# A change to a kernel

A Trainium2 kernel in raw Bass. Each change is traced through the code before it is run; then its result is given, and at the end why.

## The inputs

From the reference program:

~~~python
kernel_name = 'mk_conv_attn_hybrid_d2_conv_nhwc768_r4_8cf580'
~~~

The reference program's inputs, by name, type and shape:

~~~text
x: float32 [4, 16, 16, 192]
L0_conv_in_proj_w: float32 [192, 192]
L0_conv_conv_w: float32 [96, 1, 3, 3]
L0_conv_conv_b: float32 [96]
L0_conv_x_proj_w: float32 [4, 44, 96]
L0_conv_dt_projs_w: float32 [4, 96, 12]
L0_conv_dt_projs_b: float32 [4, 96]
L0_conv_A_logs: float32 [384, 16]
L0_conv_Ds: float32 [384]
L0_conv_out_norm_g: float32 [96]
L0_conv_out_norm_b: float32 [96]
L0_conv_out_proj_w: float32 [192, 96]
L1_attn_w_qkv: float32 [576, 192]
L1_attn_b_qkv: float32 [576]
L1_attn_w_proj: float32 [192, 192]
L1_attn_b_proj: float32 [192]
L1_attn_projection: float32 [64, 16]
L1_ffn_Wq: float32 [192, 192]
L1_ffn_bq: float32 [192]
L1_ffn_Wk: float32 [192, 192]
L1_ffn_bk: float32 [192]
L1_ffn_Wv: float32 [192, 192]
L1_ffn_bv: float32 [192]
L1_ffn_Wr: float32 [192, 12]
L1_ffn_br: float32 [12]
L1_ffn_Wo: float32 [192, 192]
L1_ffn_bo: float32 [192]
L1_ffn_ln_g: float32 [192]
L1_ffn_ln_b: float32 [192]
~~~

## The kernel

This version passes the check below. Parts that the changes do not touch are left out, as marked.

~~~python
from contextlib import ExitStack
import concourse.bass as bass
from concourse import mybir
F32 = mybir.dt.float32
BF16 = mybir.dt.bfloat16
ALU = mybir.AluOpType
ACT = mybir.ActivationFunctionType
AX_X = mybir.AxisListType.X
P = 128
IMAGES, SIDE, CH = 4, 16, 192
L = SIDE * SIDE
HALVES = 2
IMG = IMAGES // HALVES
TOK = IMG * L
TILES = TOK // P
CK = CH // 2
DI, NS, RANK, DIRS = 96, 16, 12, 4
GRP = P // NS
UNITS = DI // GRP
CHUNK = 32
CHUNKS = DI // CHUNK
PER_CHUNK = CHUNK // GRP
XROWS = RANK + 2 * NS
GN_SIZE = CH // 32
HEADS, HD, FEAT, TOPK = 12, 16, 64, 6
HPC = CK // HD
PAIRS = HEADS // 2
KERNEL_EPS = 0.001
RING = 3
SLOTS = 3
STATE_SLOTS = 4
# ... lines 32 to 38 stand in the diff
BESIDE_SECOND = 60
ADD_Y = 3
ACC_ROWS = IMG * (SIDE + 2) - 2
SCANS = HALVES * DIRS
SLOT_COUNT = SCANS * UNITS
FINAL_RING = 8
ATTN_STEPS = (["yT", "yn", "gT", "o", "tn", "tT", "q0", "q1", "q2", "kv00", "kv01", "kv10", "kv11", "cx", "at", "aT",
               "p", "un", "hT", "lg", "cr"])
FFN_STEPS = ["wq", "wk", "wv", "fq", "fk", "fv"] + [f"h{j}" for j in range(TOPK + 2)] + ["cT", "fo", "rn"]
WEIGHT_STEPS = (["w_out", "w_pbd"] + [f"w_qk{i}{rc}{c}" for i in range(2) for rc in range(2) for c in range(2)]
                + ["w_v", "w_proj", "w_f0", "w_f1", "w_f2"])
PE_COST = {"q0": 2.4, "q1": 2.4, "q2": 2.4, "kv00": 2.3, "kv01": 2.3, "kv10": 2.3, "kv11": 2.3, "cx": 3, "at": 3.5, "wq": 2, "wk": 2,
           "wv": 2, "fq": 2.4, "fk": 2.4, "fv": 2, "o": 3, "p": 3, "lg": 4, "h0": 3, "h1": 3.5, "h2": 3.5, "h3": 3.5, "h4": 3.5, "h5": 3.5}
PE_COST_ELSE = 1.5
NO_PRODUCT = {"yn", "tn", "un", "rn", "conv0", "conv1", "silu"}
def side_work():
    beside = [[] for _ in range(SLOT_COUNT)]
    for at, step in ((1, "xh"), (3, "conv0"), (4, "conv1"), (6, "silu"), (8, "z")):
        beside[at].append((step, 1))
    for i, step in enumerate(WEIGHT_STEPS):
        beside[12 + 2 * i].append((step, 0))
    order = [(step, n) for step in ATTN_STEPS + FFN_STEPS for n in (0, 1)]
    first = DIRS * UNITS + 5
    with_costs = [PE_COST.get(step, PE_COST_ELSE) for step, _ in order[:BESIDE_SECOND]]
    done = 0.0
    for u in range(first, SLOT_COUNT):
        while order and done < sum(with_costs) * (u + 1 - first) / (SLOT_COUNT - first) - 1e-6:
            done += PE_COST.get(order[0][0], PE_COST_ELSE)
            beside[u].append(order.pop(0))
    attn = [(step, n) for step in ATTN_STEPS for n in (2, 3)]
    rest = []
    while attn:
        rest += attn[:2] + order[:1]
        attn, order = attn[2:], order[1:]
    rest += order + [(step, n) for step in FFN_STEPS for n in (2, 3)]
    return beside, rest
def products(step, n):
    if step in NO_PRODUCT:
        return []
    if step in WEIGHT_STEPS:
        return [step]
    if step[0] == "h" and step[1:].isdigit():
# ... lines 81 to 97 stand in the diff
    plan, held = {}, [0] * FINAL_RING
    for i, name in enumerate(names):
        at = i % RING if i < early else (i - early) % FINAL_RING
        plan[name] = (i, at, held[at])
        held[at] += 1
    return plan
def hybrid_kernel(nc, x, in_proj_w, conv_w, conv_b, x_proj_w, dt_w, dt_b, A_logs, Ds, norm_g, norm_b, out_proj_w,
                  w_qkv, b_qkv, w_proj, b_proj, projection, Wq, bq, Wk, bk, Wv, bv, Wr, br, Wo, bo, ln_g, ln_b, out):
    ring = ring_plan()
    x_d = x.rearrange("b h w c -> (b h w) c").rearrange("(t p) c -> p t c", p=P)
    out_d = out.rearrange("b h w c -> (b h w) c").rearrange("(t p) c -> p t c", p=P)
    with ExitStack() as ctx:
        ctx.enter_context(nc.allow_non_contiguous_dma(reason="small parameter vectors"))
        def sb(name, shape, dt=F32):
            return ctx.enter_context(nc.sbuf_tensor(name, shape, dt))
        def shared(name, *tenants):
            def words(shape, dt):
                n = 1
                for d in shape[1:]:
                    n *= d
                return n * (2 if dt == BF16 else 4) // 4
            room = sb(name, [P, max(sum(words(*t) for t in tenant) for tenant in tenants)])
            views = []
            for tenant in tenants:
                at = 0
                for shape, dt in tenant:
                    ap = room[0:shape[0], at:at + words(shape, dt)]
                    at += words(shape, dt)
# ... lines 126 to 131 left out
                    views.append(ap)
# ... lines 133 to 160 left out
        a_log = sb("a_log", [P, DIRS * UNITS])
        a_neg = sb("a_neg", [P, DIRS * UNITS])
# ... lines 163 to 175 left out
        inw, xpw, dtw, alog, ze, tn = shared("room_h", [([DI, 2, CH], F32), ([XROWS, DIRS, DI], F32), ([DI, DIRS, RANK], F32),
                                                        ([DIRS * UNITS, P], F32)], [([P, TILES, DI], F32)],
# ... lines 178 to 196 left out
        step2 = sb("step2", [DI, 2, TOK])
        hi = sb("hi", [DI, 2, TOK], BF16)
        mid = sb("mid", [DI, 2, TOK], BF16)
        lo = sb("lo", [DI, 2, TOK], BF16)
# ... lines 201 to 205 left out
        fq.append(xs_room[:, 0, 0, :].rearrange("p (c l) -> p c l", c=2))
# ... lines 207 to 244 left out
        S = {n: sem("s_" + n) for n in (
            "w_in w_xp w_alog w_small w_gb w_qkv w_proj w_ffn w_wo w_bo zeroed const const2 ones ident filled repl small neg_a "
            "gn_turned gn_stats gn_dev gn_var gn_eps gn_rsqrt gn_bias xn padded z_kept gate_e gate_s conv conv_e xs0 xs "
            "a_exp sp_t sp_s sp_l sp_max sp_in sp_exp sp_ln step hi rest mid lo stack bc_step bc_inp decay drive state outp y_mm y_ev y_part "
# ... lines 249 to 257 left out
        beside, rest = side_work()
        def fetched(eng, name):
            eng.wait_ge(S["filled"], ring[name][0] + 1)
        def reuse(eng, name):
            _, at, held = ring[name]
            if held:
                eng.wait_ge(free[at], held)
# ... lines 265 to 272 left out
        def _(sp):
            for h in range(HALVES):
                sp.dma_start(x_tok[:, h * TILES:(h + 1) * TILES, :], x_d[:, h * TILES:(h + 1) * TILES, :]).then_inc(S["x"][h], 16)
            sp.dma_start(inw[:], in_proj_w.rearrange("(o p) c -> p o c", p=DI)).then_inc(S["w_in"], 16)
            sp.dma_start(xpw[:], x_proj_w.rearrange("k r c -> r k c")).then_inc(S["w_xp"], 16)
            sp.dma_start(dtw[:], dt_w.rearrange("k c r -> c k r")).then_inc(S["w_xp"], 16)
            sp.dma_start(alog[:], A_logs.rearrange("(g c) n -> g (c n)", c=GRP)).then_inc(S["w_alog"], 16)
            sp.dma_start(cw[:], conv_w.rearrange("c a y x -> c (a y x)")).then_inc(S["w_small"], 16)
            sp.dma_start(cb[:, 0:1], conv_b.rearrange("(c a) -> c a", a=1)).then_inc(S["w_small"], 16)
            sp.dma_start(dtb[:], dt_b.rearrange("k c -> c k")).then_inc(S["w_small"], 16)
            sp.dma_start(dsk[:], Ds.rearrange("(k c) -> c k", c=DI)).then_inc(S["w_small"], 16)
            sp.dma_start(opw[:], out_proj_w.rearrange("(o p) c -> p o c", p=CK)).then_inc(S["w_in"], 16)
            for i, v in enumerate((norm_g, norm_b)):
                sp.dma_start(gb[:, i, 0:DI], v.rearrange("(a c) -> a c", a=1).to_broadcast([P, DI])).then_inc(S["w_gb"], 16)
            for i, v in enumerate((ln_g, ln_b)):
                sp.dma_start(gb[:, 2 + i, :], v.rearrange("(a c) -> a c", a=1).to_broadcast([P, CH])).then_inc(S["w_gb"], 16)
            sp.dma_start(qkvw[:, :, 0:CH], w_qkv.rearrange("(o p) c -> p o c", p=CK)).then_inc(S["w_qkv"], 16)
            sp.dma_start(qkvw[:, :, CH], b_qkv.rearrange("(o p) -> p o", p=CK)).then_inc(S["w_qkv"], 16)
            sp.dma_start(proj[:], projection).then_inc(S["w_qkv"], 16)
            sp.dma_start(pjw[:, :, 0:CH], w_proj.rearrange("(o p) c -> p o c", p=CK)).then_inc(S["w_proj"], 16)
            sp.dma_start(pjw[:, :, CH], b_proj.rearrange("(o p) -> p o", p=CK)).then_inc(S["w_proj"], 16)
            for i, (w, b) in enumerate(((Wq, bq), (Wk, bk), (Wv, bv))):
                sp.dma_start(fw[:, i, :, :], w.rearrange("(o p) c -> p o c", p=CK)).then_inc(S["w_ffn"], 16)
                sp.dma_start(fT[:, i, :, CH], b.rearrange("(o p) -> p o", p=CK)).then_inc(S["w_ffn"], 16)
            sp.dma_start(wr[0:CK, :, :], Wr.rearrange("(o p) c -> p o c", p=CK)).then_inc(S["w_wo"], 16)
            sp.dma_start(wr[CK:CK + 1, 1, :], br.rearrange("(a c) -> a c", a=1)).then_inc(S["w_wo"], 16)
            sp.dma_start(wo[:], Wo.rearrange("(o p) c -> p o c", p=CK)).then_inc(S["w_wo"], 16)
            for i in range(IMG):
                sp.dma_start(wos[i][CK:CK + 1, :], bo.rearrange("(a c) -> a c", a=1)).then_inc(S["w_bo"], 16)
            for n in range(SCANS):
# ... lines 303 to 309 stand in the diff
            for n in range(IMAGES):
                h, b = n // IMG, n % IMG
                sp.wait_ge(S["fin"], n + 1)
                sp.dma_start(out_d[:, 2 * n:2 * n + 2, :], res[:, 2 * b:2 * b + 2, :]).then_inc(S["outd"][b], 16)
            for b in range(IMG):
                sp.wait_ge(S["outd"][b], 16 * HALVES)
        @block.gpsimd
        def _(pool):
            g = nc.gpsimd
            g.memset(ident[:], 0.0).then_inc(S["zeroed"], 1)
            g.memset(avg6[:], 1.0 / GN_SIZE).then_inc(S["zeroed"], 1)
            g.memset(pmask[:], 1.0).then_inc(S["zeroed"], 1)
            g.memset(band[:], 1.0).then_inc(S["zeroed"], 1)
            g.memset(spread[:], 0.0).then_inc(S["zeroed"], 1)
            g.memset(dmatch[:], 0.0).then_inc(S["zeroed"], 1)
            g.memset(tri[:], 1.0).then_inc(S["zeroed"], 1)
            pool.wait_ge(S["zeroed"], 7)
            g.affine_select(out=ident[:], in_=ident[:], pattern=[[-1, P]], compare_op=ALU.not_equal, fill=1.0,
                            base=0, channel_multiplier=1).then_inc(S["ident"], 1)
            avg = avg6[:].rearrange("p (g e) -> p g e", e=GN_SIZE)
            groups = CK // GN_SIZE
            at = NS * (DI - GRP)
# ... lines 332 to 335 left out
            g.affine_select(out=band[:], in_=band[:], pattern=[[-NS, 2 * DI - GRP]], compare_op=ALU.is_ge,
                            fill=0.0, base=at, channel_multiplier=1).then_inc(S["const"], 1)
# ... lines 338 to 342 left out
            g.affine_select(out=band[:], in_=band[:], pattern=[[NS, 2 * DI - GRP]], compare_op=ALU.is_ge,
                            fill=0.0, base=NS - 1 - at, channel_multiplier=-1).then_inc(S["const"], 1)
# ... lines 345 to 352 left out
            for part in range(3):
                g.affine_select(out=sel_s, in_=sel_s, pattern=[[-GRP, PER_CHUNK], [-1, GRP], [0, NS]],
                                compare_op=ALU.not_equal, fill=1.0, base=-CHUNK * part,
                                channel_multiplier=1).then_inc(S["const2"], 1)
                pool.wait_ge(S["const2"], part + 1)
# ... lines 358 to 360 left out
                g.affine_select(out=dmatch[:, 0:HD], in_=dmatch[:, 0:HD], pattern=[[-1, HD]], compare_op=ALU.not_equal,
                                fill=1.0, base=-HD * i, channel_multiplier=1).then_inc(S["const2"], 1)
                pool.wait_ge(S["const2"], 5 + i)
            for j in range(TOPK):
                g.memset(slot_no[:, j:j + 1], float(j)).then_inc(S["const2"], 1)
            def orders(h):
                pool.wait_ge(S["xs0"], IMG * (h + 1))
                grid = xs[:, h, 0, :].rearrange("p (b y x) -> p b x y", b=IMG, x=SIDE)
                rows = xs[:, h, 0, :].rearrange("p (b l) -> p b l", b=IMG)
                for b in range(IMG):
                    g.tensor_copy(xs[:, h, 1, b * L:(b + 1) * L].rearrange("p (x y) -> p x y", x=SIDE),
                                  grid[:, b, :, :]).then_inc(S["xs"], 1)
                g.tensor_copy(xs[:, h, 2, :].rearrange("p (b l) -> p b l", b=IMG), rows[:, :, ::-1]).then_inc(S["xs"], 1)
                for b in range(IMG):
                    g.tensor_copy(xs[:, h, 3, b * L:(b + 1) * L].rearrange("p (x y) -> p x y", x=SIDE),
                                  grid[:, b, ::-1, ::-1]).then_inc(S["xs"], 1)
            def series(n):
                pool.wait_ge(S["sp_exp"], n + 1)
                if n > 0:
                    pool.wait_ge(S["sp_max"], n)
# ... lines 381 to 392 stand in the diff
                    taken(pool, f"C{n}")
                pool.wait_ge(S["state"], u + 1)
                if u >= SLOTS:
                    pool.wait_ge(S["y_mm"], u - SLOTS + 1)
                g.tensor_tensor(outp[:, u % SLOTS, :], state[:, u % STATE_SLOTS, :], c_rep[:, n % 2, :],
                                ALU.mult).then_inc(S["outp"], 1)
            def side(step, n):
                h, b = n // IMG, n % IMG
                ts = slice(2 * b, 2 * b + 2)
                if step == "silu":
                    orders(n)
                for at, (tag, where) in enumerate((("y", "yT"), ("t", "o"), ("u", "p"), ("r", "fo"))):
                    if step == where:
                        inv_sqrt(rs[:, at, ts], mv[:, at, ts, 1], "eps_" + tag, n + 1, "rsqrt_" + tag)
                if step == "yn":
                    pool.wait_ge(S["norm_y"], 3 * (n + 1))
                    g.tensor_tensor(yn[:, ts, :], yn[:, ts, :], z[:, h, ts, :], ALU.mult).then_inc(S["gate"], 1)
                if step == "cr":
                    taken(pool, f"cr_{n}")
                    if n >= IMG:
                        pool.wait_ge(S["sel"], 4 * (n - 1))
                    for i in range(2):
                        for u, w in ((0, 1), (1, 2)):
                            g.tensor_scalar(hot[:, u, i, b, :], slot_no[:], col[:, 0, i, b:b + 1], col[:, w, i, b:b + 1],
                                            ALU.is_equal, ALU.mult).then_inc(S["hot"], 1)
                    pool.wait_ge(S["hot"], 4 * (n + 1))
                    if n >= IMG:
                        fetched(pool, f"wv_{n - IMG}")
                    for i in range(2):
                        g.tensor_tensor(sel_m[:, b, i, :, :], dmatch[:].unsqueeze(1).to_broadcast([CK, TOPK, 2 * HD]),
                                        hot[:, 0, i, b, :].unsqueeze(2).to_broadcast([CK, TOPK, 2 * HD]), ALU.mult).then_inc(S["sel"], 1)
                        g.tensor_tensor(sel_u[:, b, i, :, :], dmatch[:, 0:HD].unsqueeze(1).to_broadcast([CK, TOPK, HD]),
                                        hot[:, 1, i, b, :].unsqueeze(2).to_broadcast([CK, TOPK, HD]), ALU.mult).then_inc(S["sel"], 1)
                if step == "rn":
                    pool.wait_ge(S["norm_r"], 4 * (n + 1))
# ... lines 428 to 445 stand in the diff
            for item in rest:
                side(*item)
        @block.scalar
        def _(act):
            a = nc.scalar
            def evac(name, *copies):
                fetched(act, name)
                for dst, src in copies:
                    ins = a.copy(dst, src)
                ins.then_inc(freed(name), 1)
            a.preload_act_table_set("natural_log_exp_and_others")
            evac("w_in", (inT[:].rearrange("p a b -> p (a b)"), bank("w_in")[0:CK, 0:2 * CH]))
            src = bank("w_xp")[0:DI, 0:DIRS * XROWS].rearrange("p (k r) -> p k r", k=DIRS)
            evac("w_xp", *[(pre_w[:, k, DI + i * P:DI + (i + 1) * P].rearrange("p (c n) -> p c n", n=NS),
                            src[:, k, RANK + NS * i:RANK + NS * (i + 1)].unsqueeze(1).to_broadcast([DI, GRP, NS]))
                           for i in range(2) for k in range(DIRS)])
            evac("w_dt", (dtT[:].rearrange("p a b -> p (a b)"), bank("w_dt")[0:RANK, 0:DIRS * DI]))
            evac("w_fold", (pre_w[:, :, 0:DI], bank("w_fold")[0:DI, 0:DIRS * DI].rearrange("p (k c) -> p k c", k=DIRS)))
            taken(act, "w_alog")
            a.activation(a_neg[:], a_log[:], ACT.Exp).then_inc(S["a_exp"], 1)
# ... lines 466 to 473 left out
            def front(step, h):
# ... lines 475 to 480 left out
                if step == "z":
                    src = bank(f"z_{h}")[:, 0:TILES * DI].rearrange("p (t c) -> p t c", t=TILES)
                    fetched(act, f"z_{h}")
                    a.copy(z[:, h, :, :], src).then_inc(S["z_kept"], 1)
# ... lines 485 to 500 left out
                    a.activation(sg[:], sg[:], ACT.Exp, scale=-1.0).then_inc(S["conv_e"], 1)
            group_normed(0)
            act.wait_ge(S["const"], 8)
            front("xh", 0)
            front("silu", 0)
            group_normed(1)
            def weights(step):
                if step == "w_out":
                    evac("w_out", (outT[:], bank("w_out")[0:DI, 0:CH]))
                elif step[:4] == "w_qk":
                    i, rc, c = (int(d) for d in step[4:])
                    rows, n = CK + c, HPC * FEAT
                    dst = qw[0:rows, c, rc * n:(rc + 1) * n] if i == 0 else kvw[0:rows, c, rc, 0:n]
                    evac(step, (dst, bank(step)[0:rows, 0:n]))
                elif step in ("w_v", "w_proj"):
                    srcs = bank(step)[:, 0:2 * CH].rearrange("p (c o k) -> p c o k", c=2, o=2)
                    dsts = [kvw[0:CK + c, c, :, HPC * FEAT:] if step == "w_v" else
                            pjT[0:CK + c, c, :].rearrange("p (o k) -> p o k", o=2) for c in range(2)]
                    evac(step, *[(dsts[c], srcs[0:CK + c, c, :, :]) for c in range(2)])
                elif step[:3] == "w_f":
                    evac(step, (fT[:, int(step[3]), :, 0:CH], bank(step)[0:CK, 0:2 * CH].rearrange("p (o k) -> p o k", o=2)))
# ... lines 522 to 528 stand in the diff
                act.wait_ge(S["sp_in"], n + 1)
                if n > 0:
                    act.wait_ge(S["sp_s"], n)
                a.activation(spe[:], spl[:], ACT.Exp).then_inc(S["sp_exp"], 1)
                act.wait_ge(S["sp_exp"], n + 1)
                a.activation(spl[:], spe[:], ACT.Ln, bias=1.0).then_inc(S["sp_ln"], 1)
            def pre_bc(n, which):
                name, dst, gone = (f"B{n}", b_rep, "drive") if which == "B" else (f"C{n}", c_rep, "outp")
                fetched(act, name)
# ... lines 538 to 551 stand in the diff
                    act.wait_ge(S["state"], u - SLOTS + 1)
                at = u % (DIRS * UNITS)
                a.activation(decay[:, u % SLOTS, :, 1:L],
                             step_bc[u % 2][:, :].rearrange("p (b l) -> p b l", b=IMG)[:, :, 1:L],
                             ACT.Exp, scale=a_neg[:, at:at + 1]).then_inc(S["decay"], 1)
            def turned_probs(n, j):
                p, m = n % IMG, n // IMG * TOPK + j
                if m >= 2:
                    fetched(act, f"pv{n - IMG * (j < 2)}{(j - 2) % TOPK}")
                name = f"pt{n}{j}"
                evac(name, (probT[p][:, m % 2, :, :].rearrange("p a b -> p (a b)"), bank(name)[:, :]))
            def exp_scores(n, j):
                p, m = n % IMG, n // IMG * TOPK + j
                name = f"s{n}{j}"
                act.wait_ge(S["prob_bias"][p], m + 1)
                if m >= 2:
                    fetched(act, f"pt{n - IMG * (j < 2)}{(j - 2) % TOPK}")
                    act.wait_ge(S["prob_rec"][p], m - 1)
                for q in range(2):
                    a.activation(prob[p][:, m % 2, q, :], bank(name)[:, q * L:(q + 1) * L], ACT.Exp,
                                 bias=nmaxs[p][:, m % 2, q:q + 1], scale=HD ** -0.5,
                                 accum_out=psum_row[p][:, m % 2, q:q + 1]).then_inc(S["prob"][p] if q == 0 else freed(name), 1)
            def side(step, n):
# ... lines 575 to 593 left out
                elif step[:2] == "kv":
# ... lines 595 to 597 left out
                    a.copy(v1[:, t, j * HPC:(j + 1) * HPC, 0:HD],
                           bank(name)[:, HPC * FEAT:HPC * FEAT + CK].rearrange("p (h d) -> p h d", d=HD)).then_inc(freed(name), 1)
                elif step == "cx":
                    fetched(act, name)
                    src = bank(name)[:, 0:PAIRS * 2 * (HD + 1)].rearrange("p (i d) -> p i d", i=PAIRS)
                    a.copy(cbd[0:FEAT, b, :, 0:HD + 1], src[0:FEAT, :, 0:HD + 1]).then_inc(S["ctx_lo"], 1)
                    a.copy(cbd[FEAT:P, b, :, HD + 1:], src[FEAT:P, :, HD + 1:]).then_inc(freed(name), 1)
# ... lines 605 to 610 left out
                elif step == "wv":
                    src = bank(name)
                    if n == 0:
                        act.wait_ge(S["w_bo"], 16 * IMG)
                    evac(name, (wsv[p][0:CK, 0, :], src[0:CK, 0:CK]), (wsv[p][0:CK + 1, 1, :], src[0:CK + 1, CK:2 * CK]),
                         (wos[p][0:CK, :], src[0:CK, CH:2 * CH]))
                elif step in ("fq", "fk"):
                    dst = (fq if step == "fq" else fk)[p]
                    evac(name, (dst[:, 0, :], bank(name)[:, 0:L]), (dst[0:64, 1, :], bank(name)[0:64, L:2 * L]))
                elif step == "fv":
                    evac(name, (fv[p][:].rearrange("p a b -> p (a b)"), bank(name)[:, 0:2 * CK]))
                elif step[0] == "h":
                    j = int(step[1:])
                    if 0 < j <= TOPK:
                        turned_probs(n, j - 1)
                    if j < TOPK:
                        exp_scores(n, j)
                elif step == "cT":
                    evac(name, (cT[p][0:CK, :], bank(name)[0:CK, 0:L]))
            pre_raw(0)
            pre_softplus(0)
# ... lines 632 to 659 stand in the diff
        def _(dve):
            v = nc.vector
            v.memset(decay[:], 0.0).then_inc(S["ones"], 1)
            v.memset(tT[CK:CK + 1, :, :], 1.0).then_inc(S["ones"], 1)
            for i in range(IMG):
                v.memset(cT[i][CK:CK + 1, :], 1.0).then_inc(S["ones"], 1)
            v.memset(v1[:, :, :, HD:HD + 1], 1.0).then_inc(S["ones"], 1)
            v.memset(cbd[:], 0.0).then_inc(S["ones"], 1)
            v.memset(rin[CK:CK + 1, :, :], float(L)).then_inc(S["ones"], 1)
            for i in range(4):
                h, c = i // 2, i % 2
                dve.wait_ge(S["gn_turned"], i + 1)
                for b in range(IMG):
                    v.bn_stats(gst[:, c * IMAGES + h * IMG + b, :], gn_banks[i][0:CK, b * L:(b + 1) * L]).then_inc(S["gn_stats"], 1)
            dve.wait_ge(S["gn_stats"], 8)
            for s in range(8):
                v.bn_aggr(gmv[:, s, :], gst[:, s, :]).then_inc(S["gn_stats"], 1)
            fetched(dve, "w_alog")
            v.tensor_scalar(a_log[:], bank("w_alog")[:, 0:DIRS * UNITS], LOG_MAX, None, ALU.min).then_inc(freed("w_alog"), 1)
            fetched(dve, "gm")
            dve.wait_ge(S["gn_stats"], 16)
            v.tensor_copy(gmean[:], bank("gm")[0:CK, 0:8]).then_inc(freed("gm"), 1)
            taken(dve, "gm")
            v.tensor_tensor(gdv[:], gmv[:, :, 0], gmean[:], ALU.subtract).then_inc(S["gn_dev"], 1)
# ... lines 684 to 728 left out
                                           pmask[:].rearrange("p a b -> p (a b)"), ALU.mult, ALU.mult).then_inc(freed("w_pbd"), 1)
            front("conv0", 0)
            front("conv1", 0)
            dve.wait_ge(S["a_exp"], 1)
            v.tensor_scalar(a_neg[:], a_neg[:], -1.0, None, ALU.mult).then_inc(S["neg_a"], 1)
            front("silu", 0)
            def pre_clip(n):
                taken(dve, f"d{n}")
                v.tensor_scalar(spl[:], step2[:, 0, :], SOFTPLUS_LINEAR, None, ALU.min).then_inc(S["sp_in"], 1)
            def pre_ln(n):
                dve.wait_ge(S["sp_ln"], n + 1)
                v.scalar_tensor_tensor(spl[:], spe[:], SERIES_BELOW, spl[:], ALU.is_ge, ALU.mult).then_inc(S["sp_l"], 1)
            def pre_max(n):
                dve.wait_ge(S["sp_l"], 2 * n + 1)
                v.tensor_tensor(step2[:, 0, :], step2[:, 0, :], spl[:], ALU.max).then_inc(S["sp_l"], 1)
                dve.wait_ge(S["sp_l"], 2 * n + 2)
                dve.wait_ge(S["sp_s"], n + 1)
                v.tensor_tensor(step2[:, 0, :], step2[:, 0, :], sps[:], ALU.max).then_inc(S["sp_max"], 1)
            def pre_inp(n):
                h, k = n // DIRS, n % DIRS
                dve.wait_ge(S["sp_max"], n + 1)
# ... lines 750 to 755 stand in the diff
                    taken(dve, f"B{n}")
                if u >= STATE_SLOTS:
                    dve.wait_ge(S["outp"], u - STATE_SLOTS + 1)
                dve.wait_ge(S["bc_inp"], u + 1)
                v.tensor_tensor(drive[:, u % STATE_SLOTS, :], b_rep[:, n % 2, :], inp_bc[u % 2][:, :],
                                ALU.mult).then_inc(S["drive"], 1)
            def scan(u):
                dve.wait_ge(S["drive"], u + 1)
                dve.wait_ge(S["decay"], u + 1)
                v.tensor_tensor_scan(state[:, u % STATE_SLOTS, :], decay[:, u % SLOTS, :, :].rearrange("p b l -> p (b l)"),
                                     drive[:, u % STATE_SLOTS, :], 0.0, ALU.mult, ALU.add).then_inc(S["state"], 1)
            def add_y(n):
                h, k = n // DIRS, n % DIRS
                dve.wait_ge(S["y_mm"], UNITS * (n + 1))
                rows = y_sum[:].rearrange("p (b l) -> p b l", b=IMG)
                turned = y_sum[:].rearrange("p (b y x) -> p b x y", b=IMG, x=SIDE)
                if n > 0:
                    dve.wait_ge(S["y_ev"], n)
                if k == 0:
                    dve.wait_ge(S["small"], 1)
                    if h:
                        fetched(dve, f"yT_{IMG * h - 1}")
                    v.scalar_tensor_tensor(y_sum[:], xs[:, h, 0, :], dsum[:, 0:1], y_acc[0:DI, :],
                                           ALU.mult, ALU.add).then_inc(S["y_ev"], 1)
                elif k == 2:
                    v.tensor_tensor(rows, rows, y_acc[0:DI, :].rearrange("p (b l) -> p b l", b=IMG)[:, :, ::-1],
                                    ALU.add).then_inc(S["y_ev"], 1)
                else:
                    for b in range(IMG):
                        src = y_acc[0:DI, b * L:(b + 1) * L].rearrange("p (x y) -> p x y", x=SIDE)
                        if k == 3:
                            src = src[:, ::-1, ::-1]
                        v.tensor_tensor(turned[:, b, :, :], turned[:, b, :, :], src, ALU.add).then_inc(S["y_ev" if b else "y_part"], 1)
# ... lines 789 to 797 left out
            def normed(n, i, dst, src_of, tag):
                b = n % IMG
                dve.wait_ge(S["rsqrt_" + tag], n + 1)
                for t in range(2):
                    v.tensor_scalar(dst[:, 2 * b + t, :], src_of(t), mv[:, i, 2 * b + t, 0:1], rs[:, i, 2 * b + t:2 * b + t + 1],
                                    ALU.subtract, ALU.mult).then_inc(S["norm_" + tag], 1)
            def normed_affine(n, i, dst, src_of, tag, gain, bias, product=None):
# ... lines 805 to 808 left out
                for t in range(2):
                    v.scalar_tensor_tensor(dst[:, 2 * b + t, :], src_of(t), mv[:, i, 2 * b + t, 0:1], gain, ALU.subtract,
# ... lines 811 to 821 left out
            def route(n):
# ... lines 823 to 845 left out
                v.tensor_tensor(val_[:, 1, :], msum_, lg_, ALU.subtract).then_inc(S["vals"], 1)
# ... lines 847 to 868 left out
            def side(step, n):
# ... lines 870 to 899 left out
                elif step == "at":
# ... lines 901 to 916 left out
                    fetched(dve, name)
                    if n >= IMG:
                        dve.wait_ge(S["hot"], 4 * (n - 1))
                    v.tensor_copy(col[:, :, :, b], bank(name)[0:CK, 0:6].rearrange("p (u i) -> p u i", u=3)).then_inc(freed(name), 1)
                elif step[0] == "h" and step != "hT":
                    j = int(step[1:])
                    if 0 < j <= TOPK:
                        sum_reciprocal(n, j - 1)
                    if j > 1:
                        weighted(n, j - 2)
                    if j < TOPK:
                        row_max(n, j)
                elif step == "fo":
                    if h:
                        dve.wait_ge(S["outd"][b], 16 * h)
                    residual(res[:, ts, :], hn[:, ts, :], name)
                    statistics(n, 3, lambda t: res[:, 2 * b + t, :], "r", 1e-12)
                elif step == "rn":
                    normed_affine(n, 3, res, lambda t: res[:, 2 * b + t, :], "r", gb[:, 2, :], gb[:, 3, :])
            pre_clip(0)
# ... lines 937 to 954 stand in the diff
            add_y(SCANS - 1)
            for item in rest:
                side(*item)
        @block.tensor
        def _(pe):
            t_ = nc.tensor
            idn = ident[:]
            def begin(name):
                reuse(pe, name)
                return bank(name)
            def done(ins):
                ins.then_inc(S["filled"], 1)
            pe.wait_ge(S["ident"], 1)
            for i in range(4):
                h, c = i // 2, i % 2
                if c == 0:
                    pe.wait_ge(S["x"][h], 16)
                for t in range(TILES):
                    ins = t_.transpose(gn_banks[i][0:CK, t * P:(t + 1) * P], x_tok[:, h * TILES + t, c * CK:(c + 1) * CK], idn)
                ins.then_inc(S["gn_turned"], 1)
            b_ = begin("w_in")
# ... lines 976 to 996 left out
            done(t_.transpose(b_[:, 0:DIRS * UNITS], alog[:], ident[0:DIRS * UNITS, 0:DIRS * UNITS]))
# ... lines 998 to 1005 left out
            def front(step, h):
# ... lines 1007 to 1011 left out
                else:
                    for t in range(TILES):
                        for c in range(2):
                            at = h * TOK + t * P
                            ins = t_.matmul(b_[:, t * DI:(t + 1) * DI], xnT[:, c, at:at + P], inT[:, c, DI:2 * DI],
# ... lines 1017 to 1047 left out
            def pre(n, parts="dBC"):
                h, k = n // DIRS, n % DIRS
                if k == 0:
                    pe.wait_ge(S["xs0"], IMG * (h + 1))
                else:
                    pe.wait_ge(S["xs"], 5 * (h + 1))
                for part in parts:
                    at, m = {"d": (0, DI), "B": (DI, P), "C": (DI + P, P)}[part]
                    b_ = begin(f"{part}{n}")
                    done(t_.matmul(b_[0:m, :], pre_w[:, k, at:at + m], xs[:, h, k, :], start=True, stop=True))
            def spread_out(u):
                n, g12 = u // UNITS, u % UNITS
                j, q = g12 // PER_CHUNK, g12 % PER_CHUNK
                if g12 == 0:
# ... lines 1062 to 1070 left out
            def sum_states(u):
                n, g12 = u // UNITS, u % UNITS
                pe.wait_ge(S["outp"], u + 1)
                if g12 == 0 and n > 0:
                    pe.wait_ge(S["y_ev"], n)
                at = DI - GRP - GRP * g12
                t_.matmul(y_acc[0:DI, :], band[:, at:at + DI], outp[:, u % SLOTS, :],
                          start=(g12 == 0), stop=(g12 == UNITS - 1)).then_inc(S["y_mm"], 1)
# ... lines 1079 to 1108 left out
            def side(step, n):
# ... lines 1110 to 1156 left out
                elif step[:2] == "kv":
                    at, j, w = at0 + int(step[2]) * P, int(step[3]), HPC * FEAT + CK
                    for c in range(2):
                        ins = t_.matmul(b_[:, 0:w], tT[0:CK + c, c, at:at + P], kvw[0:CK + c, c, j, :], start=(c == 0), stop=(c == 1))
# ... lines 1161 to 1171 left out
                elif step == "at":
                    taken(pe, f"cx_{n}")
                    w = 2 * (HD + 1)
                    for t in range(2):
                        for i in range(PAIRS):
                            at = (t * PAIRS + i) * w
                            ins = t_.matmul(b_[:, at:at + w], qp[:, i, at0 + t * P:at0 + (t + 1) * P], cbd[:, b, i, :],
# ... lines 1179 to 1224 left out
                elif step in ("fq", "fk"):
                    wi = int(step == "fk")
                    taken(pe, f"w{step[1]}_{n}")
                    for lo_, m, at in ((0, P, 0), (P, 64, L)):
                        for c in range(2):
                            ins = t_.matmul(b_[0:m, at:at + L], wsel[p][0:CK + c, wi, c, lo_:lo_ + m],
# ... lines 1231 to 1236 left out
                            ins = t_.matmul(b_[:, t * CK:(t + 1) * CK], hT[0:CK + c, c, at0 + t * P:at0 + (t + 1) * P],
                                            wsv[p][0:CK + c, c, :], start=(c == 0), stop=(c == 1))
                    done(ins)
                    for w in "qkv":
                        taken(pe, f"f{w}_{n}")
                elif step == "cT":
                    for j in range(TOPK):
                        taken(pe, f"pv{n}{j}")
                    for q in range(2):
                        ins = t_.transpose(b_[0:CK, q * P:(q + 1) * P], cx[p][:, q, :], idn)
                    done(ins)
                elif step == "fo":
                    taken(pe, f"cT_{n}")
                    for q in range(2):
                        ins = t_.matmul(b_[:, q * CH:(q + 1) * CH], cT[p][:, q * P:(q + 1) * P], wos[p][:], start=True, stop=True)
                    done(ins)
            front("xh", 0)
            front("z", 0)
            pre(0)
            pe.wait_ge(S["const2"], CONST2)
            pe.wait_ge(S["ones"], ONES)
# ... lines 1258 to 1274 stand in the diff
            for item in rest:
                side(*item)
_INS = ["x"] + ["L0_conv_" + n for n in ("in_proj_w", "conv_w", "conv_b", "x_proj_w", "dt_projs_w", "dt_projs_b", "A_logs",
                                         "Ds", "out_norm_g", "out_norm_b", "out_proj_w")]
_INS += ["L1_attn_" + n for n in ("w_qkv", "b_qkv", "w_proj", "b_proj", "projection")]
_INS += ["L1_ffn_" + n for n in ("Wq", "bq", "Wk", "bk", "Wv", "bv", "Wr", "br", "Wo", "bo", "ln_g", "ln_b")]
_OUTS = [((4, 16, 16, 192), "float32")]
def kernel(**inputs):
    import numpy as _np
    import concourse.bacc as _bacc
    from concourse import mybir as _mybir
    from concourse.bass_utils import run_bass_kernel_spmd as _run
    nc = _bacc.Bacc("TRN2", target_bir_lowering=False, num_devices=1)
    arrays, args = {}, []
    for name in _INS:
        a = _np.ascontiguousarray(inputs[name])
        arrays[f"in_{name}_dram"] = a
        args.append(nc.dram_tensor(f"in_{name}_dram", a.shape, _mybir.dt.from_np(a.dtype), kind="ExternalInput").ap())
    for i, (shape, dtype) in enumerate(_OUTS):
        dt = _mybir.dt.from_np(_np.dtype(dtype))
        args.append(nc.dram_tensor(f"out_{i}_dram", shape, dt, kind="ExternalOutput").ap())
# ... lines 1296 to 1299 left out
~~~

## The check

Each version is built for the chip and then run in the instruction-level simulator with its race detector on. The run must end, and the outputs must be finite and agree with the reference within bounds. A version can fail by a data race, a semaphore race, a deadlock, NaN or inf, wrong values, a read of memory that it has not written, or a refusal by the build. The simulator fills memory that was never written with NaN and refuses most reads of bytes that still belong to an earlier tile.

## Change 1, to the kernel above

~~~diff
--- before.py
+++ after.py
@@ -32,7 +32,14 @@
 Y_LAG = 3
 SOFTPLUS_LINEAR = 40.0
 SERIES_BELOW = 0.0025
-PRE_RAW, PRE_CLIP, PRE_LN, PRE_MAX, PRE_INP, PRE_HI, PRE_MID, PRE_B, PRE_C = 0, 1, 2, 4, 5, 6, 7, 5, 8
+PRE_RAW, PRE_CLIP, PRE_LN, PRE_SERIES, PRE_MAX = -3, -2, -1, -1, 0
+PRE_INP = 1
+PRE_HI = (1, 2)
+PRE_REST = (2, 4)
+PRE_MID = (3, 5)
+PRE_LO = (4, 6)
+PRE_B = 6
+PRE_C = 8
 LOG_MAX = 82.0
 CONST2 = 3 + 1 + HPC + TOPK
 ONES = 7
@@ -81,17 +88,20 @@
         j = int(step[1:])
         return [f"pt{n}{j - 1}"] * (0 < j <= TOPK) + [f"pv{n}{j - 2}"] * (j > 1) + [f"s{n}{j}"] * (j < TOPK)
     return [f"{step}_{n}"]
-def pre_at(u):
-    return u // UNITS + 1, u % UNITS
+def preparing(u, at):
+    n = (u - at) // UNITS + 1
+    if u == 0 and at < 0:
+        return 1
+    return n if (u - at) % UNITS == 0 and 1 <= n < SCANS and (at >= 0 or n > 1) else None
 def ring_plan():
     beside, rest = side_work()
     names = ["w_in", "w_xp", "w_dt", "w_fold", "w_alog", "gm", "gv", "xh_0", "z_0", "d0", "B0", "C0"]
     for u in range(SLOT_COUNT):
-        n, g12 = pre_at(u)
         for item in beside[u]:
             names += products(*item)
-        if n < SCANS:
-            names += [f"d{n}"] * (g12 == PRE_RAW) + [f"B{n}"] * (g12 == PRE_B) + [f"C{n}"] * (g12 == PRE_C)
+        for part, at in (("d", PRE_RAW), ("B", PRE_B), ("C", PRE_C)):
+            if preparing(u, at):
+                names.append(f"{part}{preparing(u, at)}")
     early = len(names)
     for item in rest:
         names += products(*item)
@@ -303,7 +313,7 @@
                 if n >= 2:
                     sp.wait_ge(S["bc_inp"], UNITS * (n - 1))
                 for part, (src, s) in enumerate(((hi, "hi"), (mid, "mid"), (lo, "lo"))):
-                    sp.wait_ge(S[s], n + 1)
+                    sp.wait_ge(S[s], 2 * (n + 1))
                     for j in range(CHUNKS):
                         sp.dma_start(stack[CHUNK * part:CHUNK * (part + 1), n % 2, j, :],
                                      src[CHUNK * j:CHUNK * (j + 1), :, :]).then_inc(S["stack"], 16)
@@ -381,12 +391,9 @@
                 g.tensor_scalar(sps[:], spe[:], -0.5, 1.0, ALU.mult, ALU.add).then_inc(S["sp_t"], 1)
                 pool.wait_ge(S["sp_t"], n + 1)
                 g.tensor_tensor(sps[:], sps[:], spe[:], ALU.mult).then_inc(S["sp_s"], 1)
-            def left_of_hi(n):
-                pool.wait_ge(S["hi"], n + 1)
-                g.tensor_tensor(step2[:], step2[:], hi[:], ALU.subtract).then_inc(S["rest"], 1)
-            def left_of_mid(n):
-                pool.wait_ge(S["mid"], n + 1)
-                g.tensor_tensor(lo[:], step2[:], mid[:], ALU.subtract).then_inc(S["lo"], 1)
+            def left_of_mid(n, i):
+                pool.wait_ge(S["mid"], 2 * n + i + 1)
+                g.tensor_tensor(lo[:, i, :], step2[:, i, :], mid[:, i, :], ALU.subtract).then_inc(S["lo"], 1)
             def weigh(u):
                 n, g12 = u // UNITS, u % UNITS
                 if g12 == 0:
@@ -428,18 +435,16 @@
                     g.tensor_tensor(res[:, ts, :], res[:, ts, :], x_tok[:, 2 * n:2 * n + 2, :], ALU.add).then_inc(S["fin"], 1)
             orders(0)
             series(0)
-            left_of_hi(0)
-            left_of_mid(0)
+            left_of_mid(0, 0)
+            left_of_mid(0, 1)
             for u in range(SLOT_COUNT):
-                n, g12 = pre_at(u)
                 if u > 0:
                     weigh(u - 1)
-                if n < SCANS and g12 == PRE_LN:
-                    series(n)
-                if n < SCANS and g12 == PRE_HI:
-                    left_of_hi(n)
-                if n < SCANS and g12 == PRE_MID:
-                    left_of_mid(n)
+                if preparing(u, PRE_SERIES):
+                    series(preparing(u, PRE_SERIES))
+                for i in range(2):
+                    if preparing(u, PRE_LO[i]):
+                        left_of_mid(preparing(u, PRE_LO[i]), i)
                 for item in beside[u]:
                     side(*item)
             weigh(SLOT_COUNT - 1)
@@ -522,7 +527,7 @@
             def pre_raw(n):
                 fetched(act, f"d{n}")
                 if n > 0:
-                    act.wait_ge(S["lo"], n)
+                    act.wait_ge(S["lo"], 2 * n)
                 a.activation(step2[:, 0, :], bank(f"d{n}")[0:DI, :], ACT.Identity,
                              bias=dtb[:, n % DIRS:n % DIRS + 1]).then_inc(freed(f"d{n}"), 1)
             def pre_softplus(n):
@@ -538,14 +543,14 @@
                 if n >= 2:
                     act.wait_ge(S[gone], UNITS * (n - 1))
                 a.copy(dst[:, n % 2, :], bank(name)[:, :]).then_inc(freed(name), 1)
-            def pre_hi(n):
-                act.wait_ge(S["step"], n + 1)
+            def pre_hi(n, i):
+                act.wait_ge(S["step"] if i else S["sp_max"], n + 1)
                 if n > 0:
                     act.wait_ge(S["stack"], 16 * 9 * n)
-                a.copy(hi[:], step2[:]).then_inc(S["hi"], 1)
-            def pre_mid(n):
-                act.wait_ge(S["rest"], n + 1)
-                a.copy(mid[:], step2[:]).then_inc(S["mid"], 1)
+                a.copy(hi[:, i, :], step2[:, i, :]).then_inc(S["hi"], 1)
+            def pre_mid(n, i):
+                act.wait_ge(S["rest"], 2 * n + i + 1)
+                a.copy(mid[:, i, :], step2[:, i, :]).then_inc(S["mid"], 1)
             def expo(u):
                 act.wait_ge(S["bc_step"], u + 1)
                 if u >= SLOTS:
@@ -632,28 +637,29 @@
             front("z", 0)
             pre_bc(0, "B")
             pre_bc(0, "C")
-            pre_hi(0)
-            pre_mid(0)
+            for i in range(2):
+                pre_hi(0, i)
+            for i in range(2):
+                pre_mid(0, i)
             act.wait_ge(S["neg_a"], 1)
             act.wait_ge(S["ones"], ONES)
             for u in range(SLOT_COUNT):
-                n, g12 = pre_at(u)
                 expo(u)
-                if n < SCANS:
-                    if g12 == PRE_CLIP:
-                        pre_softplus(n)
-                    if g12 == PRE_HI:
-                        pre_hi(n)
-                    if g12 == PRE_MID:
-                        pre_mid(n)
+                if preparing(u, PRE_CLIP):
+                    pre_softplus(preparing(u, PRE_CLIP))
+                for i in range(2):
+                    if preparing(u, PRE_HI[i]):
+                        pre_hi(preparing(u, PRE_HI[i]), i)
+                    if preparing(u, PRE_MID[i]):
+                        pre_mid(preparing(u, PRE_MID[i]), i)
                 for item in beside[u]:
                     side(*item)
-                if n < SCANS and g12 == PRE_RAW:
-                    pre_raw(n)
-                if n < SCANS and g12 == PRE_B:
-                    pre_bc(n, "B")
-                if n < SCANS and g12 == PRE_C:
-                    pre_bc(n, "C")
+                if preparing(u, PRE_RAW):
+                    pre_raw(preparing(u, PRE_RAW))
+                if preparing(u, PRE_B):
+                    pre_bc(preparing(u, PRE_B), "B")
+                if preparing(u, PRE_C):
+                    pre_bc(preparing(u, PRE_C), "C")
             for item in rest:
                 side(*item)
         @block.vector
@@ -750,6 +756,9 @@
                 if k > 0:
                     dve.wait_ge(S["xs"], 5 * (h + 1))
                 v.tensor_tensor(step2[:, 1, :], step2[:, 0, :], xs[:, h, k, :], ALU.mult).then_inc(S["step"], 1)
+            def left_of_hi(n, i):
+                dve.wait_ge(S["hi"], 2 * n + i + 1)
+                v.tensor_tensor(step2[:, i, :], step2[:, i, :], hi[:, i, :], ALU.subtract).then_inc(S["rest"], 1)
             def drive_of(u):
                 n = u // UNITS
                 if u % UNITS == 0:
@@ -937,18 +946,21 @@
             pre_ln(0)
             pre_max(0)
             pre_inp(0)
+            left_of_hi(0, 0)
+            left_of_hi(0, 1)
             front("z", 0)
             for u in range(SLOT_COUNT):
-                n, g12 = pre_at(u)
-                if g12 == ADD_Y and u > UNITS:
-                    add_y(n - 2)
+                if u % UNITS == ADD_Y and u > UNITS:
+                    add_y(u // UNITS - 1)
                 drive_of(u)
                 if u > 0:
                     scan(u - 1)
-                if n < SCANS:
-                    for at, part in ((PRE_CLIP, pre_clip), (PRE_LN, pre_ln), (PRE_MAX, pre_max), (PRE_INP, pre_inp)):
-                        if g12 == at:
-                            part(n)
+                for at, part in ((PRE_CLIP, pre_clip), (PRE_LN, pre_ln), (PRE_MAX, pre_max), (PRE_INP, pre_inp)):
+                    if preparing(u, at):
+                        part(preparing(u, at))
+                for i in range(2):
+                    if preparing(u, PRE_REST[i]):
+                        left_of_hi(preparing(u, PRE_REST[i]), i)
                 for item in beside[u]:
                     side(*item)
             scan(SLOT_COUNT - 1)
@@ -1258,17 +1270,15 @@
             pe.wait_ge(S["xn"], 8)
             spread_out(0)
             for u in range(SLOT_COUNT):
-                n, g12 = pre_at(u)
                 if u + 1 < SLOT_COUNT:
                     spread_out(u + 1)
                 if u >= Y_LAG:
                     sum_states(u - Y_LAG)
                 for item in beside[u]:
                     side(*item)
-                if n < SCANS:
-                    for part, at in (("d", PRE_RAW), ("B", PRE_B), ("C", PRE_C)):
-                        if g12 == at:
-                            pre(n, part)
+                for part, at in (("d", PRE_RAW), ("B", PRE_B), ("C", PRE_C)):
+                    if preparing(u, at):
+                        pre(preparing(u, at), part)
             for u in range(SLOT_COUNT - Y_LAG, SLOT_COUNT):
                 sum_states(u)
             pe.wait_ge(S["y_ev"], SCANS)
~~~

### Trace

1. Hunks in order.
 - Constants: the PRE_* slots are rewritten. RAW, CLIP, LN, SERIES become -3, -2, -1, -1. MAX is 0, INP 1, and HI, REST, MID, LO are pairs.
 - `pre_at` becomes `preparing(u, at)`, and the ring order of `d`, `B`, `C` follows it.
 - SP: the waits on `hi`, `mid`, `lo` become `2 * (n + 1)`.
 - Pool: `left_of_hi` is removed, and `left_of_mid` is split in halves of `lo`, `step2`, `mid`.
 - Pool loop: prologue and slots are altered.
 - ACT: `pre_raw` waits `lo >= 2n`, and `pre_hi` and `pre_mid` are split in halves.
 - ACT loop: softplus, hi, mid come before side work, and raw, B, C after it.
 - DVE: `left_of_hi` is added, with the prologue halves ahead of `front("z", 0)`. The `add_y` test is rewritten and the loop slots altered.
 - PE: the loop order of `d`, `B`, `C` uses `preparing`.

2. Values of `preparing`. GRP = 128 // 16 = 8, UNITS = 96 // 8 = 12, SCANS = 8, SLOT_COUNT = 96.
 - At = -3: u = 0 returns 1 by the special line. At u = 9, 12 // 12 + 1 = 2. At u = 21 it is 3, at u = 69 it is 7, and u = 81 gives 8, which is rejected.
 - At = -2: u = 0 gives 1, u = 10 gives 2. At = -1: u = 0 gives 1, u = 11 gives 2.
 - At = 0: u = 0 gives 1, u = 12 gives 2. At = 8: u = 8 gives 1, u = 80 gives 7.
 - Each n from 1 to 7 comes up once per part. For n = 1, RAW, CLIP, LN, SERIES and MAX all fall into slot u = 0, so order inside that slot matters on each engine.

3. Counts of the split semaphores. Each of `hi`, `rest`, `mid`, `lo` rises by two per n, first half 0 and then half 1. `left_of_hi(n, i)` waits `hi >= 2n + i + 1`, `pre_mid` waits `rest` at the same number, and `left_of_mid` waits `mid` likewise. For n = 1, i = 1 that is 4, met by the fourth increment. SP waits 2(n + 1) = 4. `pre_raw(2)` at u = 9 waits `lo >= 4`, whose last increment is issued at u = 6. The counts agree.

4. Half 0 of hi may start on `sp_max`, before `step`. Does it collide with `pre_inp`? Both only read `step2[:, 0]`, while `pre_inp` writes `step2[:, 1]`. The subtraction on half 0 is issued on DVE after `pre_inp` reads half 0. Does that later write overtake the read? For n = 0 `pre_inp(0)` directly precedes it, but `left_of_hi` overwrites the same bytes in an instruction that waits for `hi`. The Trainium skill's VectorE page describes a next op that waits for the pipe to empty, and a held order only for reads of fresh data. No failure is shown here.

5. Slot u = 0 on ACT. The issue order is:
 - `expo(0)`;
 - `if preparing(u, PRE_CLIP): pre_softplus(...)`, with value 1, so `pre_softplus(1)`;
 - hi and mid halves: `preparing(0, 1)` computes (-1) // 12 + 1 = 0 with remainder 11, so none;
 - `beside[0]`, empty;
 - `if preparing(u, PRE_RAW): pre_raw(...)`, so `pre_raw(1)`.

 Softplus for n = 1 therefore stands ahead of raw for n = 1 on the same queue. Is softplus independent of raw?

6. `pre_softplus(1)` begins `act.wait_ge(S["sp_in"], n + 1)`, that is `sp_in >= 2`. The increment of `sp_in` is in `pre_clip`: `v.tensor_scalar(spl[:], step2[:, 0, :], ...).then_inc(S["sp_in"], 1)`. The prologue's `pre_clip(0)` gives 1. The second comes from `pre_clip(1)`, issued by DVE at u = 0.

7. `pre_clip(1)` first calls `taken(dve, "d1")`. The body of `taken` is among the lines left out; its uses (after a PE product, before use of the copied data) show it waits for the bank's release. The release of `d1` is `.then_inc(freed(f"d{n}"), 1)` in `pre_raw`. In the ring, names 0 to 11 run from `w_in` to `C0`, and `beside[0]` is empty, so `d1` is number 12, at = 12 % 3 = 0, held = 4 (`w_in`, `w_fold`, `w_dt`'s neighbours excluded).

8. Correction to the list in step 7: the earlier holders of bank 0 are numbers 0, 3, 6 and 9: `w_in`, `w_fold`, `gv`, `d0`. The fifth release can come only from `d1`, since number 15 is filled only after the fifth. So no other increment can satisfy `taken(dve, "d1")`.

9. The cycle: ACT is at `sp_in >= 2`; DVE `pre_clip(1)` is at the release of `d1`; that release is `pre_raw(1)`, behind ACT's blocked wait. Could `pre_raw(1)` have been issued earlier? The ACT prologue is fully printed from `pre_raw(0)`, `pre_softplus(0)` through `front("z", 0)`, the two `pre_bc`, the hi and mid halves and the two waits. It holds none. PE's `pre(1, "d")` at u = 0 fills the bank but cannot release it. The old code had RAW = 0 and CLIP = 1, so raw stood in the preceding slot. For n = 2 the order would be fine (9, 10, 11), so only n = 1 is broken.

10. Other engines at that point: Pool `series(1)` waits `sp_exp >= 2`, which comes from ACT's blocked softplus. DVE never reaches `pre_ln(1)`. PE stalls once `step_bc` buffers or rings run out. Nothing frees the loop.

11. A possible earlier cycle in the prologue: DVE `left_of_hi(0, 0)` now precedes `front("z", 0)`. It waits `hi >= 1`, issued on ACT after `pre_bc(0, "C")`. `C0` is number 11, bank 2, held 3, the last holder being `z_0` (number 8). The printed ACT copy of z increments `z_kept`, not `freed("z_0")`. Whether DVE's `front("z", 0)` releases it lies in lines left out. If it does, that is a hang too, and a sooner one.

12. Remaining places. `add_y`: u % 12 == 3 and u > 12 gives u = 15 with n = 0, up to u = 87 with n = 6, as before. The new DVE subtraction has fp32 and bf16 SBUF inputs both starting at partition 0, so it is legal and in one quadrant. PE and `ring_plan` both issue side products and then d, B, C, so their order agrees.

13. Weighing: the cycle of steps 5 to 9 is certain on every schedule, because each queue takes its waits in order. The uncertain one of step 11 has the same kind of result. No race is met before it in the printed lines. The forecast is a run that never ends, stuck in the prologue or in slot 0.

Verdict before the run: it deadlocks (chance of passing: 3 in 100).

### Result

The version deadlocked.

~~~text
DeadlockException: Deadlock detected!
simulate(): machine quiescent with 43 timeline(s) still parked — deadlock:
  core 0 I-1757: parked on SemWait { wait: SyncWait { sync_type: semaphore, id: 204, ant_name: Some("s_free0"), wait_mode: sem_ge_imm, wait_value: Some(5), wait_reg: None }, receive_overhead_ns: 7 }
  core 0 I-278: parked on SemWait { wait: SyncWait { sync_type: semaphore, id: 141, ant_name: Some("s_sp_exp"), wait_mode: sem_ge_imm, wait_value: Some(2), wait_reg: None }, receive_overhead_ns: 8 }
  core 0 I-3244: parked on SemWait { wait: SyncWait { sync_type: semaphore, id: 151, ant_name: Some("s_decay"), wait_mode: sem_ge_imm, wait_value: Some(2), wait_reg: None }, receive_overhead_ns: 29 }
[cut]
~~~

## Trying a fix

Steps 5 to 9 found it. `s_free0` >= 5 is `d1`'s release, which step 7's `pre_clip(1)` needs; `s_sp_exp` >= 2 is step 10's `series(1)`, and `s_decay` >= 2 is the later `scan(1)`. `pre_raw(1)` must precede `pre_softplus(1)` on ACT, while later raws stay after side work.

~~~diff
--- before.py
+++ after.py
@@ -646,4 +646,6 @@
             for u in range(SLOT_COUNT):
                 expo(u)
+                if u == 0:
+                    pre_raw(preparing(u, PRE_RAW))
                 if preparing(u, PRE_CLIP):
                     pre_softplus(preparing(u, PRE_CLIP))
@@ -655,5 +657,5 @@
                 for item in beside[u]:
                     side(*item)
-                if preparing(u, PRE_RAW):
+                if u > 0 and preparing(u, PRE_RAW):
                     pre_raw(preparing(u, PRE_RAW))
                 if preparing(u, PRE_B):
~~~

In slot 0 PE fills `d1` without needing ACT's softplus, `lo` reaches 2 in the prologue, and ACT then releases `d1` before it waits for `sp_in` >= 2. `beside[0]` is empty, so the ring order holds, and each raw is still issued once. The remaining risk is the prologue order of `left_of_hi` and `front("z", 0)` in left-out lines, or a race that the deadlock hid. The wait on `series(1)` suggests that the prologue got through. Chance of passing: 85 in 100.

The patched version passed the check.

The run confirms that ACT's order in slot 0 was the fault and that the prologue doubt in the forecast was none; it shows nothing of a chip, on which the patched version was not run. The patch cures the fault and gives up no part of the change: `pre_raw(1)` only moves ahead of `pre_softplus(1)`, and later raws keep their place. One reading in the try was wrong: the wait `s_decay` >= 2 is not `scan(1)`, since VectorE takes its instructions in order and stands at `pre_clip(1)`, ahead of it. It fits PE waiting in `spread_out` for a free `step_bc` buffer, as step 10 expects, but those lines are left out. The printed lines show no other place to mend.

## Why change 1 failed

Within one in-order queue, a wait can be met only by work that does not itself need anything issued later on that queue, through another engine included. The rule comes from the code, with the Trainium skill's statement that the ScalarE and VectorE queues are strict FIFO. The old kernel was protected by `PRE_RAW` 0 and `PRE_CLIP` 1: raw stood a slot earlier than clip and softplus, for n = 1 as well. The new line `if u == 0 and at < 0` took that distance away for n = 1 alone. A chip would hang too (not run).

The trace in hindsight. The forecast was right and its cause is the real one: steps 5, 6, 8 and 9 decide it. Step 4 is false where it says "a held order only for reads of fresh data": the Trainium skill's VectorE page makes an instruction held by differing start quadrants, not by fresh data. Step 7's parenthesis about `w_in` and `w_fold` was muddled and step 8 put it right. Steps 7 and 11 rested on left-out lines: the body of `taken`, which the message's value 5 fits, and the release of `z_0`. The prologue cycle doubted in step 11 is settled: the patched version keeps `left_of_hi(0, 0)` ahead of `front("z", 0)` and ends, so that doubt was no fault.

To carry over. When a pipeline's slots are renumbered so that several stages of one item share a slot, list each engine's issue order in that slot and check that no stage waits on a stage issued later on the same queue, through another engine included.
